# A change to a kernel

A Trainium2 kernel in raw Bass. Each change is traced through the code before it is run; then its result is given, and at the end why.

## The inputs

From the reference program:

~~~python
kernel_name = 'mk_perceiver_d1_seqx_r2_65d08a'
~~~

The reference program's inputs, by name, type and shape:

~~~text
x: float32 [16, 64, 512]
ctx_1024: float32 [16, 1601, 512]
L0_xattn_Wq: float32 [512, 512]
L0_xattn_bq: float32 [512]
L0_xattn_Wk: float32 [512, 512]
L0_xattn_bk: float32 [512]
L0_xattn_Wv: float32 [512, 512]
L0_xattn_bv: float32 [512]
L0_attn_Wq: float32 [64, 512]
L0_attn_Wk: float32 [64, 512]
L0_attn_Wphi: float32 [64]
L0_attn_Wy_w: float32 [512, 512]
L0_attn_Wy_b: float32 [512]
L0_attn_We_w: float32 [512, 64]
L0_attn_We_b: float32 [512]
L0_ffn_gate_weight: float32 [8, 512]
L0_ffn_e_score_correction_bias: float32 [8]
L0_ffn_gate_proj: float32 [8, 256, 512]
L0_ffn_up_proj: float32 [8, 256, 512]
L0_ffn_down_proj: float32 [8, 512, 256]
~~~

## The kernel

This version passes the check below. Parts that the changes do not touch are left out, as marked.

~~~python
from contextlib import ExitStack
import concourse.bass as bass
from concourse import mybir
F32 = mybir.dt.float32
F32R = mybir.dt.float32r
I32 = mybir.dt.int32
ALU = mybir.AluOpType
ACT = mybir.ActivationFunctionType
AX = mybir.AxisListType
ds = bass.ds
LN_EPS = 1e-5
EPS_RHO = 1e-8
# ... lines 13 to 15 left out
P = 128
def perceiver_kernel(nc, x, ctx, ctx_t, wq, bq, wk, bk, wv_t, bv, wqk_t, wphi, wy_t, wy_b, we_t, we_b,
# ... lines 18 to 21 left out
    E, _, I2 = gu_t.shape
    I = I2 // 2
    KD = D // P
    NP = B * SQ // P
# ... lines 26 to 29 left out
    TAIL = SK - (NT - 1) * P
    GROUPS = [(0, 4), (4, 7), (7, 10), (10, 13)]
    RING = 10
# ... lines 33 to 39 stand in the diff
    STRIP = P // 4
    STAGE = ((0, 8), (8, 20))
    WHOLE = (5, 8)
# ... lines 43 to 50 left out
    FIRST_B = LOADS.index(STAGE[1][0])
    NGU, NDN = 8, 7
# ... lines 53 to 63 left out
    with ExitStack() as stack:
        base = (nc.sbuf_base + 63) // 64 * 64
        cursor = [base]
        def place(name, shape, dt=F32, at=None):
            n = 4
            for s in shape[1:]:
                n *= s
            where = cursor[0] if at is None else at
            if at is None:
                cursor[0] += (n + 31) // 32 * 32
            return nc.alloc_sbuf_tensor_at(name, shape, dt, offset=where)
# ... lines 75 to 131 left out
        gu_hi = [place(f"gu_hi{j}", [P, KD, I2], F32R, at=at_plane + 8192 * j) for j in range(2)]
        gu_lo = [place(f"gu_lo{j}", [P, KD, I2], F32R, at=at) for j, at in enumerate(
                 [at_keys, at_keys + 8192, at_vals, at_vals + 8192, at_vals + 16384] + [at_proj + 8192 * j for j in (1, 2, 3)])]
        xt_hi = [place("xt_hi0", [P, KD, P], F32R, at=at_vals + 32768), place("xt_hi1", [P, KD, P], F32R, at=at_proj)]
# ... lines 136 to 147 left out
        h_sb = place("h_sb", [P, I], at=at_probs + 1024)
        ht = [place(f"ht{j}", [P, I // P, P], at=at_probs + 2048 + 1024 * j) for j in range(2)]
        beat = place("beat", [P, 4, E, E], at=at_probs + 4096)
# ... lines 151 to 157 stand in the diff
        x3t_probs = place("x3t3", [P, KD, P], at=at_probs_t)
        o_sb = [place(f"o_sb{j}", [P, D], at=at_probs_t + 2048 * j) for j in range(2)]
        at_x_in = cursor[0]
# ... lines 161 to 166 left out
        xt_lo = [nt_lo, nt_hi]
# ... lines 168 to 173 left out
        mask = place("mask", [P, 2, NP, E])
        small = {"score": place("score", [P, NP * E])}
# ... lines 176 to 207 left out
        small["masked0"] = place("masked0", [P, 4 * E])
        for name, n in (("ones", 2), ("bq_c", KD), ("bk_c", KD), ("kbias", KD), ("cq", NP), ("c0", 1), ("phi_c", 1),
                        ("low_rows", 16), ("minus_low", 1), ("eps_ln", 1), ("eps_rho", 1), ("mx", NCH), ("mx1", 1), ("smax", 1), ("ebias", 1),
                        ("sums", NCH), ("ssum", 1), ("rinv", 1), ("st3", 6 * NP), ("mv3", 2 * NP), ("sd3", NP), ("rs3", NP), ("st1", 6 * NP), ("mv1", 2 * NP), ("sd1", NP),
                        ("rs1", NP), ("st2", 6), ("mv2", 2), ("sd2", 1), ("rs2", 1), ("mx16", 8), ("den", 1),
                        ("den1", 1), ("rden", 1)):
# ... lines 214 to 220 stand in the diff
        gate_sb = place("gate_sb", [P, KD, E])
        row_i = place("row_i", [P, NTILE], I32)
        token_i = place("token_i", [P, NTILE], I32)
        expert_i = place("expert_i", [P, len(LOADS)], I32)
        w12 = place("w12", [P, 2 * NP])
        last_grid = place("last_grid", [P, 2 * NP, 4], at=at_probs + 4096)
# ... lines 227 to 233 stand in the diff
        assert at_late[0] <= late_end, at_late[0] - late_end
        assert cursor[0] <= nc.sbuf_usable_end, cursor[0]
        ps = stack.enter_context(nc.psum_tensor("ps", [P, 8, 512], F32))
        TRA, TRB, OUT, ACC = 4, 5, 6, 7
        def sem(name):
            return stack.enter_context(nc.semaphore(name))
# ... lines 240 to 246 left out
        gu_in = [sem(f"gu_in{j}") for j in range(NGU)]
# ... lines 248 to 256 left out
        pool_const, bk_rep_ok, phi_ok, bwe_ok, vec_const = (sem("pool_const"), sem("bk_rep_ok"), sem("phi_ok"),
# ... lines 258 to 278 left out
            sem("z_ok"), sem("relu_ok"), sem("root_ok"), sem("s16_mm"), sem("s16_max"),
            sem("s16_sub"), sem("s16_exp"), sem("ex_hi_ok"), sem("ex_parts_ok"))
# ... lines 281 to 287 stand in the diff
            sem("logit_mm"), sem("score_ok"), sem("gate_step"), sem("picked_ok"), sem("count_mm"),
            sem("counts_ok"), sem("expert_ok"), sem("w12_ok"), sem("restored"))
        xt_tr, gu_mm, silu_ok, h_ok, h_tr, ht_ok, down_mm, o_ok, y_ok = (
            sem("xt_tr"), sem("gu_mm"), sem("silu_ok"), sem("h_ok"), sem("h_tr"),
# ... lines 292 to 294 left out
        GU, XT, HT, O = 0, 1, 2, 3
        COUNT_BANK = (XT, ACC)
        LOGIT_BANK = (OUT, GU, TRB)
        IDS_BANK = (GU, OUT)
        SPREAD = [ACC, 1, 2, 3]
        SIXTH_SPREAD = [0, 1, 2, 3]
        X3_BANK = [ACC, TRB, ACC, TRA, GU, XT, ACC, TRA]
# ... lines 302 to 339 left out
        def _(sp):
# ... lines 341 to 407 left out
            def load_gu(n, e):
                if n >= NGU:
                    sp.wait_ge(gu_mm, LOADS[n - NGU] + 1)
# ... lines 411 to 416 left out
                sp.dma_start(gu_raw[n % NGU][:], gu_t[ds(e, 1)].rearrange("e (p k) n -> p (e k) n", p=P)
                             ).then_inc(gu_in[n % NGU], 16)
# ... lines 419 to 433 left out
            def store_rows(t):
                sp.wait_ge(y_ok, SUM_ORDER.index(t) + 1)
# ... lines 436 to 477 left out
        def _(pool):
            pool.memset(ident[:], 0.0).then_inc(pool_const, 1)
            pool.memset(sel_f[:], 0.0).then_inc(pool_const, 1)
            pool.memset(ex_t[:], 0.0).then_inc(pool_const, 1)
            pool.memset(ew_t[:], 0.0).then_inc(pool_const, 1)
            pool.memset(phi_sel[:], 0.0).then_inc(pool_const, 1)
            pool.memset(small["before"][:], 1.0).then_inc(pool_const, 1)
            pool.memset(small["low_rows"][:], 0.0).then_inc(pool_const, 1)
            pool.wait_ge(pool_const, 7)
            pool.affine_select(out=ident[:], in_=ident[:], compare_op=ALU.not_equal, fill=1.0, base=0,
                               pattern=[[-1, P]], channel_multiplier=1).then_inc(pool_const, 1)
            bf = small["before"][:, :].rearrange("p (e f) -> p e f", e=E)
            pool.affine_select(out=bf, in_=bf, compare_op=ALU.is_gt, fill=0.0, base=0,
                               pattern=[[1, E], [-1, E]], channel_multiplier=0).then_inc(pool_const, 1)
            for low in range(2):
                if low:
                    pool.wait_ge(pool_const, 11)
                for b in range(BP):
                    v = sel_f[:, :, b * A:(b + 1) * A].rearrange("p (g j) a -> p g j a", j=4)
                    pool.affine_select(out=v, in_=v, compare_op=ALU.not_equal, fill=1.0, base=-b - LOW * low,
                                       pattern=[[-2, 2], [-32, 4], [0, A]], channel_multiplier=1
                                       ).then_inc(pool_const, 1)
            v = small["low_rows"][:, :].rearrange("p (j r) -> p j r", j=4)
            pool.affine_select(out=v, in_=v, compare_op=ALU.not_equal, fill=-1.0, base=-LOW,
                               pattern=[[-32, 4], [-1, 4]], channel_multiplier=1).then_inc(pool_const, 1)
# ... lines 503 to 511 stand in the diff
                if not (isinstance(p, int) and p == 0):
                    wait_apart(pool, scored, p * NCH)
# ... lines 514 to 524 left out
            pool.iota(small["iota_p"][:], [[1, HALF]], base=0, channel_multiplier=0,
                      allow_small_or_imprecise_dtypes=True).then_inc(plan_const, 1)
            pool.iota(small["half_at"][:], [[HALF, 24]], base=0, channel_multiplier=0,
                      allow_small_or_imprecise_dtypes=True).then_inc(plan_const, 1)
            pool.iota(small["chunk_at"][:], [[P, E + 1]], base=0, channel_multiplier=0,
                      allow_small_or_imprecise_dtypes=True).then_inc(plan_const, 1)
            pool.iota(small["dump_at"][:], [[HALF, 2 * NTILE]], base=DUMP, channel_multiplier=1,
                      allow_small_or_imprecise_dtypes=True).then_inc(plan_const, 1)
            for g in range(2):
                pool.iota(small[f"token_id{g}"][:], [[NP * P, 2], [P, NP]], base=-DUMP - P * STAGE[g][0], channel_multiplier=1,
                          allow_small_or_imprecise_dtypes=True).then_inc(plan_const, 1)
            wanted = small["wanted"][:, :].rearrange("p (n s) -> p n s", s=2)
            for g in range(2):
                first, tiles, whole = (0, FIRST_B)[g], STAGE[g][1] - STAGE[g][0], WHOLE[g]
                pool.iota(wanted[:, first:first + whole, 0], [[1, whole]], base=0, channel_multiplier=0,
                          allow_small_or_imprecise_dtypes=True).then_inc(plan_const, 1)
                pool.iota(wanted[:, first:first + whole, 1], [[-2, whole]], base=2 * tiles - 1, channel_multiplier=0,
                          allow_small_or_imprecise_dtypes=True).then_inc(plan_const, 1)
                split = 2 * (tiles - whole)
                pool.iota(wanted[:, first + whole:first + whole + split, 0].rearrange("p (n s) -> p n s", s=2),
                          [[1, tiles - whole], [0, 2]], base=whole, channel_multiplier=0,
                          allow_small_or_imprecise_dtypes=True).then_inc(plan_const, 1)
                pool.iota(wanted[:, first + whole:first + whole + split, 1], [[-1, split]], base=split - 1, channel_multiplier=0,
                          allow_small_or_imprecise_dtypes=True).then_inc(plan_const, 1)
# ... lines 549 to 569 left out
            pool.iota(token_no[:], [[1, NP * P]], base=0, channel_multiplier=0,
                      allow_small_or_imprecise_dtypes=True).then_inc(plan_const, 1)
# ... lines 572 to 595 left out
        def _(act):
            for k in range(KD):
                act.dma_start(wk_sb[:, k, :], wk[k * P:(k + 1) * P, :]).then_inc(wqk_in[k], 16)
                if k == 0:
                    act.dma_start(small["bq_c"][:], bq).then_inc(bias_in, 16)
                    act.dma_start(small["bk_c"][:], bk).then_inc(bias_in, 16)
# ... lines 602 to 604 left out
            act.dma_start(small["gbias"][:], gate_bias.partition_broadcast(P)).then_inc(small_in, 16)
# ... lines 606 to 611 left out
            def root_of_var(out_ap, var_ap, done):
                act.activation(out_ap, var_ap, ACT.Sqrt, bias=small["eps_ln"][:, 0:1]).then_inc(done, 1)
# ... lines 614 to 637 left out
            act.wait_ge(pool_const, POOL_CONSTS)
# ... lines 639 to 666 left out
            def root_half(p, h):
# ... lines 668 to 672 left out
                act.activation(v, v, ACT.Sqrt, bias=small["eps_rho"][:, 0:1]).then_inc(root_ok, 1)
# ... lines 674 to 680 left out
            def exp_pairwise(p):
                act.wait_ge(s16_sub, p + 1)
                act.activation(ex[:], ex[:], ACT.Exp).then_inc(s16_exp, 1)
                act.wait_ge(s16_exp, p + 1)
                act.copy(ex_hi[:], ex[:]).then_inc(ex_hi_ok, 1)
# ... lines 686 to 704 left out
            def copy_x(i):
                act.wait_ge(xt_tr, i + 1)
                if i == 0:
                    act.wait_ge(pv_done, NP * 4)
                if i == 1:
                    act.wait_ge(vproj, NP)
                if i >= 2:
                    act.wait_ge(gu_mm, i - 1)
                into = xt_hi if i in PARTED else xt_f
                act.copy(into[i % 2][:], ps[:, XT, :].rearrange("p (k n) -> p k n", k=KD)).then_inc(xt_f_ok, 1)
            def high_gu(i):
                n = loads_of(i)[0]
                act.wait_ge(gu_in[n % NGU], 16 * (n // NGU + 1))
                act.wait_ge(gu_mm, i - 1)
                for h in range(2):
                    k = slice(2 * h, 2 * h + 2)
                    act.copy(gu_hi[i % 2][:, k, :], gu_raw[n % NGU][:, k, :]).then_inc(wsplit_hi, 1)
            def silu(i):
                act.wait_ge(gu_mm, i + 1)
                if i:
                    act.wait_ge(h_ok, i)
                act.activation(silu_sb[:], ps[:, GU, 0:I], ACT.Silu).then_inc(silu_ok, 1)
            def copy_ht(i):
                act.wait_ge(h_tr, i + 1)
                if i >= 2:
                    act.wait_ge(down_mm, i - 1)
                act.copy(ht[i % 2][:], ps[:, HT, 0:I].rearrange("p (n q) -> p n q", q=P)).then_inc(ht_ok, 1)
            def evict_o(i):
                act.wait_ge(down_mm, i + 1)
                if i >= 2:
                    act.wait_ge(o_out[i % 2], 16 * (i // 2))
                act.copy(o_sb[i % 2][:], ps[:, O, :]).then_inc(o_ok, 1)
# ... lines 737 to 777 left out
            exp_pairwise(6)
            copy_o_t(7)
            root2(7)
            copy_norm_t(7)
            copy_vy(7)
# ... lines 783 to 815 stand in the diff
            silu(6)
# ... lines 817 to 824 stand in the diff
            evict_o(7)
            high_gu(9)
            for i in range(8, NTILE):
                silu(i)
                if i + 1 < NTILE:
                    copy_x(i + 1)
                if 8 < i < NTILE - 1:
                    evict_o(i - 1)
                copy_ht(i)
# ... lines 834 to 842 left out
        def _(dve):
# ... lines 844 to 862 left out
            def apply1(h):
# ... lines 864 to 867 left out
                for t in range(4 * h, 4 * h + 4):
                    dve.tensor_scalar(rows3[:, t, :], rows3[:, t, :], sm["mv1"][:, 2 * t:2 * t + 1],
                                      sm["rs1"][:, t:t + 1], ALU.subtract, ALU.mult).then_inc(ln1_ok, 1)
# ... lines 871 to 874 left out
            def low_x1(t):
# ... lines 876 to 878 left out
                dve.tensor_tensor(lo[:, :, at], ps[:, OUT + t % 2, :].rearrange("p (k n) -> p k n", k=KD),
                                  hi[:, :, at].bitcast(F32), ALU.subtract).then_inc(turned_lo, 1)
# ... lines 881 to 914 left out
            dve.tensor_tensor(wv_lo[:], wv_raw[:], wv_hi[:].bitcast(F32), ALU.subtract).then_inc(wsplit_lo, 1)
            dve.wait_ge(wsplit_hi, 2)
            dve.tensor_tensor(wy_lo[:], wy_raw[:], wy_hi[:].bitcast(F32), ALU.subtract).then_inc(wsplit_lo, 1)
            dve.wait_ge(small_in, 16 * 10)
            dve.wait_ge(pool_const, POOL_CONSTS)
            dve.reduce_sum(sm["minus_low"][:], sm["low_rows"][:], AX.X).then_inc(vec_const, 1)
# ... lines 921 to 928 left out
            def chunk_max(p, c):
                dve.wait_ge(scored, p * NCH + c + 1)
                dve.reduce_max(sm["mx"][:, c:c + 1], ps[:, c, 0:width(c)], AX.X).then_inc(max_step, 1)
            def row_max(p):
                dve.wait_ge(max_step, p * 6 + 4)
                dve.reduce_max(sm["mx1"][:], sm["mx"][:], AX.X).then_inc(max_step, 1)
# ... lines 935 to 948 left out
            def finish_pair(p):
# ... lines 950 to 958 left out
                dve.bn_stats(sm["st3"][:, ds(p * 6, 6)], row(p)).then_inc(st3_ok, 1)
            def low_norm_t(p):
                dve.wait_ge(n_hi, p + 1)
                dve.tensor_tensor(nt_lo[:], ps[:, TRA, :].rearrange("p (k n) -> p k n", k=KD),
                                  nt_hi[:].bitcast(F32), ALU.subtract).then_inc(n_lo, 1)
# ... lines 964 to 990 left out
            def copy_probs_t(p, groups):
                for g in groups:
                    lo, hi = GROUPS[g]
# ... lines 994 to 1004 stand in the diff
            def low_o_t(p):
                dve.wait_ge(o_hi, p + 1)
                dve.tensor_tensor(nt_lo[:], ps[:, TRA, :].rearrange("p (k n) -> p k n", k=KD),
                                  nt_hi[:].bitcast(F32), ALU.subtract).then_inc(o_lo, 1)
            def pairwise_softmax(p):
                dve.wait_ge(s16_mm, p + 1)
                v = ps[:, TRB, :].rearrange("p (i j) -> p i j", j=SQ)
                dve.reduce_max(sm["mx16"][:], v, AX.X).then_inc(s16_max, 1)
                dve.wait_ge(s16_max, p + 1)
                dve.tensor_tensor(ex[:, :].rearrange("p (i j) -> p i j", j=SQ), v,
                                  sm["mx16"][:, :].unsqueeze(2).to_broadcast([P, 8, SQ]), ALU.subtract
# ... lines 1016 to 1046 left out
            def products(p, lo, hi):
                for c in range(lo, hi):
                    dve.wait_ge(spread, p * NC8 + c + 1)
                    v = plane[:, c * 512:(c + 1) * 512]
                    dve.scalar_tensor_tensor(out=v, in0=v, scalar=-ROOT_EPS_RHO, in1=ps[:, spread_bank(p, c), :],
                                             op0=ALU.add, op1=ALU.mult).then_inc(prod, 1)
            def sum_products(p, half):
                dve.wait_ge(prod, p * NC8 + (half + 1) * NC8 // 2)
                h = SQ // 2
                dve.reduce_sum(ew[:, half * h:(half + 1) * h],
                               plane[:, half * h * SQ:(half + 1) * h * SQ].rearrange("p (i j) -> p i j", j=SQ),
                               AX.X).then_inc(ew_red, 1)
# ... lines 1059 to 1063 left out
            def stats3(lo, hi):
                dve.wait_ge(st3_ok, hi)
# ... lines 1066 to 1071 left out
            def apply3(t):
                dve.wait_ge(x2_ok, t + 1)
                dve.tensor_scalar(rows3[:, t, :], rows3[:, t, :], sm["mv3"][:, 2 * t:2 * t + 1],
                                  sm["rs3"][:, t:t + 1], ALU.subtract, ALU.mult).then_inc(ln3_ok, 1)
# ... lines 1076 to 1082 left out
            def link(ins):
                ins.then_inc(gate_step, 1)
                steps[0] += 1
                dve.wait_ge(gate_step, steps[0])
# ... lines 1087 to 1100 left out
            def pick_groups(g):
# ... lines 1102 to 1110 left out
                dve.wait_ge(pool_const, GATE_CONSTS)
                link(dve.tensor_tensor(sm[f"choice{s}"][:, 0:n].rearrange("p (t e) -> p t e", e=E), score,
                                       sm["gbias"][:, :].unsqueeze(1).to_broadcast([P, T, E]), ALU.add))
# ... lines 1114 to 1117 left out
                link(dve.tensor_tensor(masked[:, 0:n].rearrange("p (t e) -> p t e", e=2), pairs_of,
                                       sm[f"gmask{s}"][:, 0:T * G].unsqueeze(2).to_broadcast([P, T * G, 2]), ALU.mult))
            def pick_experts(g):
                lo, hi = SETS[g]
                n = (hi - lo) * E
                s = min(g, 1)
                picked = sm["picked"][:, lo * E:hi * E]
                if g == 0:
# ... lines 1126 to 1146 stand in the diff
                sums = sm["base_m"][:, :].rearrange("p (s e f) -> p s e f", s=2, e=E)
                parts = sm["parts"][:, :].rearrange("p (s e) -> p s e", s=2)
                link(dve.tensor_tensor(sums, parts.unsqueeze(2).to_broadcast([P, 2, E, E]),
                                       sm["before"][:, :].rearrange("p (e f) -> p e f", e=E).unsqueeze(1).to_broadcast([P, 2, E, E]),
                                       ALU.mult))
                link(dve.reduce_sum(sm["base"][:, :].rearrange("p (s e) -> p s e", s=2), sums, AX.X))
            def start_slots(g, T):
# ... lines 1154 to 1157 left out
                dve.tensor_tensor(sm["after"][:], sm["base"][:, 0:E], sm["parts"][:, 0:E], ALU.add)
                dve.tensor_scalar(sm["top"][:], sm["base"][:, E:2 * E], -float(HALF), float(HALF * (n - 1)), ALU.mult, ALU.add)
                dve.scalar_tensor_tensor(out=single, in0=sm["parts"][:, 0:E].unsqueeze(1).to_broadcast([P, T, E]),
                                         scalar=float(P), in1=pos, op0=ALU.mult, op1=ALU.is_le)
                link(dve.scalar_tensor_tensor(out=slot_e, in0=sm["base"][:, 0:E].unsqueeze(1).to_broadcast([P, T, E]),
                                              scalar=float(P), in1=pos, op0=ALU.mult, op1=ALU.add))
# ... lines 1164 to 1169 left out
            def experts(g):
                lo, hi = ((0, FIRST_B), (FIRST_B, len(LOADS)))[g]
                m = hi - lo
                started = sm["started"][:, 0:m * 2 * E].rearrange("p (n s e) -> p n s e", s=2, e=E)
                if g == 0:
                    link(dve.tensor_scalar(sm["base"][:, E:2 * E], sm["base"][:, E:2 * E], sm["room"][:, 0:1], None, ALU.min))
                base = sm["base"][:, :].rearrange("p (s e) -> p s e", s=2)
                wanted = sm["wanted"][:, :].rearrange("p (n s) -> p n s", s=2)[:, lo:hi, :]
                link(dve.tensor_tensor(started, base.unsqueeze(1).to_broadcast([P, m, 2, E]),
                                       wanted.unsqueeze(3).to_broadcast([P, m, 2, E]), ALU.is_le))
                link(dve.reduce_sum(sm["expert_f"][:, 0:m], sm["started"][:, 0:m * 2 * E].rearrange("p (n s) -> p n s", s=2 * E),
                                    AX.X))
                link(dve.tensor_scalar(sm["expert_n"][:, 0:m], sm["expert_f"][:, 0:m], -1.0, None, ALU.add))
                dve.tensor_scalar(expert_i[:, lo:hi], sm["expert_n"][:, 0:m], E - 1, None, ALU.bitwise_and).then_inc(expert_ok, 1)
            def by_token(g, name):
                return sm[name][:, :].rearrange("p (w t) -> p w t", w=2)[:, :, 0:(NA, NP)[g]]
# ... lines 1186 to 1191 stand in the diff
                dve.tensor_tensor(by_token(g, "value"), by_token(g, f"token_id{g}"), by_token(g, "slot"), ALU.subtract)
                link(dve.tensor_copy(by_token(g, "slot_i"), by_token(g, "slot")))
                link(dve.tensor_scalar(by_token(g, "within"), by_token(g, "slot_i"), HALF - 1, None, ALU.bitwise_and))
                for t in range(0, T, 2) if g == 0 else (NA,):
                    ins = dve.tensor_tensor(one_hot[:, :, t:t + 2, :],
                                            sm["iota_p"][:, :].unsqueeze(1).unsqueeze(1).to_broadcast([P, 2, 2, HALF]),
                                            by_token(g, "within")[:, :, t:t + 2].unsqueeze(3).to_broadcast([P, 2, 2, HALF]), ALU.is_equal)
                ins.then_inc(one_hot_ok, 1)
            def mark_grid(g):
                T = (NA, NP)[g]
                n = 2 * (STAGE[g][1] - STAGE[g][0])
                link(dve.tensor_tensor(by_token(g, "start_of"), by_token(g, "slot"), by_token(g, "within"), ALU.subtract))
                grid = sm["grid"][:, 0:2 * T * n].rearrange("p (w t i) -> p w t i", w=2, i=n)
                spot = sm["spot"][:, 0:2 * T * n].rearrange("p (w t i) -> p w t i", w=2, i=n)
                for w in range(2):
                    ins = dve.tensor_tensor(spot[:, w], sm["half_at"][:, 0:n].unsqueeze(1).to_broadcast([P, T, n]),
                                            by_token(g, "start_of")[:, w].unsqueeze(2).to_broadcast([P, T, n]), ALU.is_equal)
# ... lines 1209 to 1259 left out
            def plan_rest():
# ... lines 1261 to 1263 left out
                dve.tensor_tensor(sm["pos"][:, NA * E:(NP + 1) * E].rearrange("p (t e) -> p t e", e=E),
                                  ps[:, COUNT_BANK[1], 0:3 * E].rearrange("p (t e) -> p t e", e=E),
                                  sm["shift"][:, :].unsqueeze(1).to_broadcast([P, 3, E]), ALU.add).then_inc(counts_ok, 1)
# ... lines 1267 to 1277 left out
            def take_ids(g):
                lo, hi = STAGE[g]
                dump = sm["dump_at"][:, :].rearrange("p (i h) -> p i h", h=2)
                dve.wait_ge(ids_mm, g + 1)
                for h in range(2):
                    ins = dve.tensor_tensor(row_i[h * HALF:(h + 1) * HALF, lo:hi],
                                            ps[0:HALF, IDS_BANK[g], 0:2 * (hi - lo)].rearrange("p (i h) -> p i h", h=2)[:, :, h],
                                            dump[0:HALF, lo:hi, h], ALU.add)
                link(ins)
                dve.tensor_scalar(token_i[:, lo:hi], row_i[:, lo:hi], NP * P - 1, None, ALU.bitwise_and).then_inc(ids_ok, 1)
            def weigh():
# ... lines 1289 to 1293 left out
                link(dve.scalar_tensor_tensor(out=sm["wsum"][:], in0=sm["s12"][:, 0:NP], scalar=EPS_TOPK,
                                              in1=sm["s12"][:, NP:2 * NP], op0=ALU.add, op1=ALU.add))
                link(dve.reciprocal(sm["winv"][:], sm["wsum"][:]))
                dve.tensor_tensor(w12[:, :].rearrange("p (w t) -> p w t", w=2),
                                  sm["s12"][:, :].rearrange("p (w t) -> p w t", w=2),
                                  sm["winv"][:, :].unsqueeze(1).to_broadcast([P, 2, NP]), ALU.mult).then_inc(w12_ok, 1)
            def gated(i):
                dve.wait_ge(silu_ok, i + 1)
                if i:
                    dve.wait_ge(h_tr, i)
                dve.tensor_tensor(h_sb[:], silu_sb[:], ps[:, GU, I:2 * I], ALU.mult).then_inc(h_ok, 1)
            def low_gu(i):
                n = loads_of(i)[0]
                for h in range(2):
                    k = slice(2 * h, 2 * h + 2)
                    dve.wait_ge(wsplit_hi, 2 + parted_done(i - 1, 2) + h + 1)
                    dve.tensor_tensor(gu_lo[n % NGU][:, k, :], gu_raw[n % NGU][:, k, :], gu_hi[i % 2][:, k, :].bitcast(F32),
                                      ALU.subtract).then_inc(wsplit_lo, 1)
            def low_x(i):
                dve.wait_ge(xt_f_ok, i + 1)
                dve.wait_ge(gu_mm, i - 1)
                dve.tensor_tensor(xt_lo[i % 2][:], ps[:, XT, :].rearrange("p (k n) -> p k n", k=KD),
                                  xt_hi[i % 2][:].bitcast(F32), ALU.subtract).then_inc(turned_lo, 1)
            def prepare_last():
# ... lines 1318 to 1329 left out
                for j in range(2):
                    dve.tensor_scalar(hits[j][:], token_no[:], last_token[:, j:j + 1], None, ALU.is_equal).then_inc(last_ok, 1)
# ... lines 1332 to 1338 left out
            def weigh_late(j):
# ... lines 1340 to 1343 left out
                dve.scalar_tensor_tensor(out=late_lo[j][:], in0=ps[:, O, :], scalar=row_w[:, j:j + 1],
                                         in1=late_hi[j][:].bitcast(F32), op0=ALU.mult, op1=ALU.subtract).then_inc(o_ok, 1)
# ... lines 1346 to 1354 left out
            def add_sums(t):
                dve.wait_ge(down_mm, NTILE + SUM_ORDER.index(t) + 1)
                if t in DVE_PICKS:
                    dve.wait_ge(restored, NP + 2 * DVE_PICKS.index(t) + 2)
                if t in POOL_PICKS:
                    dve.wait_ge(x_added, NP + 2 * POOL_PICKS.index(t) + 2)
                r = rows3[:, t, :]
                dve.tensor_tensor(r, ps[:, SUM_BANK[t], :], r, ALU.add).then_inc(y_ok, 1)
            def both(t, pairwise, ending):
# ... lines 1364 to 1401 left out
                    parts_of_ex(t - 1)
                if pairwise:
# ... lines 1404 to 1409 stand in the diff
                    products(t - 1, 4, 6)
                low_o_t(t)
                if pairwise:
                    products(t - 1, 6, NC8)
# ... lines 1414 to 1443 left out
            relu_half(6, 1)
            pick_experts(0)
# ... lines 1446 to 1514 stand in the diff
                gated(i)
                if i + 1 in PARTED:
# ... lines 1517 to 1538 left out
        def _(pe):
# ... lines 1540 to 1576 left out
            pe.wait_ge(pool_const, POOL_CONSTS)
# ... lines 1578 to 1603 left out
            def scores(p, chunks):
                if 0 in chunks:
                    pe.wait_ge(q_ready, p + 1)
                for c in chunks:
# ... lines 1608 to 1614 left out
                    else:
                        pe.wait_ge(prod, p * NC8 - 2 * NC8 + c + 5)
# ... lines 1617 to 1622 left out
            def first_part(p):
                pe.wait_ge(ex_t_ok, p + 1)
                if last_pair(p):
                    pe.wait_ge(prod, NP * NC8)
                pe.matmul(ps[:, TRB, 0:2], ex_t[:], small["ones"][:], start=True, stop=True).then_inc(den_mm, 1)
                if not (isinstance(p, int) and p == NP - 1):
                    pe.wait_ge(attended_ok, p + 2)
                pe.wait_ge(vy_ok, p + 1)
                pe.matmul(ps[:, OUT, :], ex_t[:], vy[:], start=True, stop=False)
# ... lines 1632 to 1652 left out
            def values_y(p, lo, hi):
                if lo == 0:
                    pe.wait_ge(n_lo, p + 1)
                    pe.wait_ge(x1_ok, p + 1)
                    if isinstance(p, int) and p == NP - 3:
                        pe.wait_ge(x3_f, 3)
                    if isinstance(p, int) and p == 0:
                        pe.wait_ge(wsplit_lo, 2)
                for k in range(lo, hi):
                    ins = split3(pe, ps[:, ACC, :], nt_hi[:, k, :], nt_lo[:, k, :], wy_hi[:, k, :], wy_lo[:, k, :],
                                 k == 0, k == KD - 1)
                if hi == KD:
                    ins.then_inc(vy_mm, 1)
# ... lines 1666 to 1711 left out
            def pairwise_scores(p):
                if isinstance(p, int) and p == 0:
                    pe.wait_ge(phi_ok, 8)
                if not (isinstance(p, int) and p == NP - 1):
                    pe.wait_ge(pt_act, p * 2 + 4)
                for c in range(NC8):
                    if c % 4 == 0:
                        pe.wait_ge(root_ok, p * 2 + c // 4 + 1)
                    j = c % 4
                    ins = pe.matmul(ps[32 * j:32 * j + 32, TRB, :], phi_sel[:, c // 4, :],
                                    plane[:, c * 512:(c + 1) * 512], start=(c < 4), stop=(c >= 4))
                ins.then_inc(s16_mm, 1)
            def project(p):
# ... lines 1725 to 1727 left out
                else:
                    pe.wait_ge(vy_ok, p)
                    if not last_pair(p):
                        pe.wait_ge(prod, p * NC8 - NC8 + 5)
# ... lines 1732 to 1738 left out
            def turn_ex(p):
                pe.wait_ge(s16_exp, p + 1)
                for m in range(4):
                    ins = pe.transpose(ps[:, TRB, m * P:(m + 1) * P], ex[:, m * P:(m + 1) * P], ident[:])
                ins.then_inc(ex_tr, 1)
            def spread_ex(p, lo, hi):
                if lo == 0:
                    pe.wait_ge(ex_parts_ok, p + 1)
                    if last_pair(p):
                        pe.wait_ge(vy_ok, NP)
                        pe.wait_ge(x2_ok, NP - 1)
                        pe.wait_ge(ex_t_ok, NP)
                    else:
                        pe.wait_ge(vy_ok, p + 1)
                        pe.wait_ge(exp_done, p * NCH + 2 * NCH)
                if isinstance(p, int) and p == 0:
                    pe.wait_ge(sel_ok, 1)
                if isinstance(p, int) and p == NP - 2:
                    pe.wait_ge(counts_ok, 1)
                    if lo >= 4:
                        pe.wait_ge(ids_ok, 1)
                for c in range(lo, hi):
                    if c >= 4:
                        pe.wait_ge(prod, p * NC8 + c - 4 + 1)
                    strip = slice(c % 4 * STRIP, (c % 4 + 1) * STRIP)
                    pe.matmul(ps[:, spread_bank(p, c), :], sel[strip, c, :], ex_parts[strip, :], start=True, stop=True
                              ).then_inc(spread, 1)
            def turn_x3(t):
                pe.wait_ge(ln3_ok, t + 1)
                free, count = {0: (x1_ok, NP - 2), 1: (den_ok, 2 * NP - 6), 2: (x3_f, 1), 3: (n_lo, NP - 2),
                               4: (exp_done, NP * NCH), 5: (exp_done, NP * NCH), 6: (prod, NP * NC8), 7: (prod, NP * NC8)}[t]
                pe.wait_ge(free, count)
# ... lines 1771 to 1786 left out
            def count(g):
                lo, hi = ((0, NA), (NA, NP))[g]
                T = hi - lo
                picked = small["picked"][:, lo * E:(hi + 1) * E]
                pe.wait_ge(picked_ok, g + 2)
                pe.wait_ge(x3_f, (NA, NP - 1)[g])
                pe.matmul(ps[:, COUNT_BANK[g], 0:(T + 1) * E], lower[:], picked, start=True, stop=False)
                for t in range(T):
                    ins = pe.matmul(ps[:, COUNT_BANK[g], (t + 1) * E:(T + 1) * E].rearrange(
                                        "p (u e) -> p u e", e=E), ones_sq[:],
                                    picked[:, t * E:(t + 1) * E].unsqueeze(1).to_broadcast([P, T - t, E]),
                                    start=False, stop=(t == T - 1))
                ins.then_inc(count_mm, 1)
            def ids(g):
                T = (NA, NP)[g]
                n = 2 * (STAGE[g][1] - STAGE[g][0])
                pe.wait_ge(one_hot_ok, g + 1)
                pe.wait_ge(grid_ok, g + 1)
                if g == 0:
                    pe.wait_ge(score_ok, 2)
                    pe.wait_ge(prod, (NP - 2) * NC8 + 1)
                else:
                    pe.wait_ge(tmp_ok, NP)
                grid = small["grid"][:, 0:2 * T * n].rearrange("p (n i) -> p n i", i=n)
                for t in range(T):
                    for w in range(2):
                        ins = pe.matmul(ps[0:HALF, IDS_BANK[g], 0:n], one_hot[:, w, t, :], grid[:, w * T + t, :],
                                        start=(t == 0 and w == 0), stop=(t == T - 1 and w == 1))
                ins.then_inc(ids_mm, 1)
            def turn_x(i):
                pe.wait_ge(xg_in[i % 4], 16 * (i // 4 + 1))
                if i == 0:
                    pe.wait_ge(prod, (NP - 2) * NC8 + 6)
                else:
                    pe.wait_ge(xt_f_ok, i)
                if i - 1 in PARTED:
                    pe.wait_ge(turned_lo, NP + parted_done(i - 1))
                for k in range(KD):
# ... lines 1825 to 1831 stand in the diff
                    pe.wait_ge(gu_in[n % NGU], 16 * (n // NGU + 1))
                if i:
                    pe.wait_ge(h_ok, i)
# ... lines 1835 to 1859 stand in the diff
                    pe.wait_ge(ht_ok, i)
                else:
                    pe.wait_ge(prod, NP * NC8 - NC8)
                for n in range(2):
                    ins = pe.transpose(ps[:, HT, n * P:(n + 1) * P],
                                       h_sb[:, :].rearrange("p (q n) -> p n q", n=2)[:, n, :], ident[:])
                ins.then_inc(h_tr, 1)
            def down(i):
                pe.wait_ge(ht_ok, i + 1)
                loads = loads_of(i)
                for n in loads:
                    pe.wait_ge(dn_in[n % NDN], 16 * (n // NDN + 1))
                if i:
                    pe.wait_ge(o_ok, i)
                rows_each = P // len(loads)
                for k in range(I // P):
                    for j, n in enumerate(loads):
                        at = slice(j * rows_each, (j + 1) * rows_each)
                        ins = pe.matmul(ps[at, O, :], ht[i % 2][:, k, at], dn_raw[n % NDN][:, k, :], start=(k == 0),
                                        stop=(k == I // P - 1))
                ins.then_inc(down_mm, 1)
# ... lines 1881 to 1937 left out
            values_y(6, 0, KD)
# ... lines 1939 to 1946 left out
            pairwise_scores(6)
            attend(7, 2)
            turn_ex(6)
            attend(7, 3, (GROUPS[3][0], GROUPS[3][0] + 1))
            count(0)
            spread_ex(6, 0, 4)
            attend(7, 3, (GROUPS[3][0] + 1, NT))
# ... lines 1954 to 1964 stand in the diff
            turn_h(0)
            gate_up(1)
# ... lines 1967 to 2006 stand in the diff
            down(7)
            def weights_of_rows():
# ... lines 2009 to 2090 left out
~~~

## The check

Each version is built for the chip and then run in the instruction-level simulator with its race detector on. The run must end, and the outputs must be finite and agree with the reference within bounds. A version can fail by a data race, a semaphore race, a deadlock, NaN or inf, wrong values, a read of memory that it has not written, or a refusal by the build. The simulator fills memory that was never written with NaN and refuses most reads of bytes that still belong to an earlier tile. The race detector takes semaphore waits and drains, with what follows from them, as order. Queue order serves between TensorE's matmuls and transposes, except in the row-tile case below; on another engine it does not order a compute instruction's write after an earlier compute instruction's read, whatever the distance. It also counts as data races, when nothing orders them, two engines on one PSUM bank and 32-partition quadrant, reads included; two matmuls from different row tiles of one tiling mode into one bank and quadrant; and two Pool instructions in which different Q7 cores both read or both write the same 16 partitions, the cores being counted from each operand's start partition. A wait on an engine's compute instruction covers its earlier compute instructions. Most reads of SBUF or PSUM bytes last written under another tensor's name are refused, padding included.

## Change 1, to the kernel above

~~~diff
--- before.py
+++ after.py
@@ -33,7 +33,7 @@
     NC8 = SQ * SQ // 512
     LOW = 8
     POOL_CONSTS = 14
-    GATE_CONSTS = POOL_CONSTS + 5
+    GATE_CONSTS = POOL_CONSTS + 4
     SETS = ((0, 4), (4, 6), (6, 8))
     NA = 6
     HALF = P // 2
@@ -151,7 +151,7 @@
         tie = place("tie", [P, 4, E, E], at=at_probs + 5120)
         early = {}
         for j, (name, n) in enumerate((("choice0", 4 * E), ("kept0", 4 * E), ("rank0", 4 * E), ("grp0", 4 * E // 2),
-                                       ("grank0", 4 * E // 2), ("gmask0", 4 * E // 2), ("index0", 4 * E), ("higher0", 4))):
+                                       ("grank0", 4 * E // 2), ("gmask0", 4 * E // 2))):
             early[name] = place(name, [P, n], at=at_probs + 128 * j)
         at_probs_t = cursor[0]
         probs_t = place("probs_t", [P, NT, P])
@@ -214,7 +214,6 @@
             small[name] = place(name, [P, n])
         small["gbias"] = place("gbias", [P, E])
         small["before"] = place("before", [P, E * E])
-        small["expert_no"] = place("expert_no", [P, E])
         small["picked"] = place("picked", [P, (NP + 1) * E])
         lower = place("lower", [P, P])
         ones_sq = place("ones_sq", [P, P])
@@ -227,7 +226,7 @@
         row_w = place("row_w", [P, 2], at=at_probs + 4096 + 256)
         last_token = place("last_token", [P, 2], at=at_probs + 4096 + 288)
         for name, n in (("choice1", 2 * E), ("grp1", E), ("grank1", E), ("gmask1", E), ("kept1", 2 * E), ("rank1", 2 * E),
-                        ("index1", 2 * E), ("higher1", 2), ("s12", 2 * NP), ("wsum", NP), ("winv", NP),
+                        ("s12", 2 * NP), ("wsum", NP), ("winv", NP),
                         ("score_m", 2 * NP * E)):
             small[name] = place(name, [P, n], at=at_late[0])
             at_late[0] += (n * 4 + 31) // 32 * 32
@@ -281,7 +280,7 @@
         ex_tr, ex_t_ok, spread, prod, ew_red, ew_ok, den_mm, den_ok, rden_ok, part_mm, tmp_ok, x2_ok = (
             sem("ex_tr"), sem("ex_t_ok"), sem("spread"), sem("prod"), sem("ew_red"), sem("ew_ok"), sem("den_mm"),
             sem("den_ok"), sem("rden_ok"), sem("part_mm"), sem("tmp_ok"), sem("x2_ok"))
-        st3_ok = sem("st3_ok")
+        st3_ok, mask_ok = sem("st3_ok"), sem("mask_ok")
         ln3_stat, ln3_sd, ln3_rs, ln3_ok, x3_tr, x3_f = (sem("ln3_stat"), sem("ln3_sd"), sem("ln3_rs"), sem("ln3_ok"),
                                                          sem("x3_tr"), sem("x3_f"))
         logit_mm, score_ok, gate_step, picked_ok, count_mm, counts_ok, expert_ok, w12_ok, restored = (
@@ -503,9 +502,7 @@
             pool.memset(lower[:], 1.0).then_inc(pool_const, 1)
             pool.memset(ones_sq[:], 1.0).then_inc(pool_const, 1)
             pool.memset(small["picked"][:], 0.0).then_inc(pool_const, 1)
-            pool.iota(small["expert_no"][:], [[1, E]], base=0, channel_multiplier=0,
-                      allow_small_or_imprecise_dtypes=True).then_inc(pool_const, 1)
-            pool.wait_ge(pool_const, POOL_CONSTS + 4)
+            pool.wait_ge(pool_const, POOL_CONSTS + 3)
             pool.affine_select(out=lower[:], in_=lower[:], compare_op=ALU.is_gt, fill=0.0, base=0,
                                pattern=[[1, P]], channel_multiplier=-1).then_inc(pool_const, 1)
             def pair_inputs(p):
@@ -783,33 +780,33 @@
             copy_x(0)
             silu(0)
             copy_x(1)
+            copy_ht(0)
             relu_first(7)
+            silu(1)
+            copy_x(2)
             root_half(7, 0)
-            copy_ht(0)
             root_half(7, 1)
             root3(6, 7)
-            copy_x(2)
-            silu(1)
-            exp_pairwise(7)
+            copy_ht(1)
             evict_o(0)
-            copy_ht(1)
             silu(2)
             copy_x(3)
+            exp_pairwise(7)
             evict_o(1)
             copy_ht(2)
+            silu(3)
             copy_x(4)
-            silu(3)
             evict_o(2)
+            copy_ht(3)
+            silu(4)
+            copy_x(5)
+            evict_o(3)
             copy_x3(6)
-            copy_ht(3)
+            copy_ht(4)
             root3(7, 8)
-            silu(4)
+            silu(5)
             copy_x3(7)
             gate_score(2)
-            copy_x(5)
-            evict_o(3)
-            copy_ht(4)
-            silu(5)
             copy_x(6)
             evict_o(4)
             copy_ht(5)
@@ -817,8 +814,8 @@
             copy_x(7)
             evict_o(5)
             copy_ht(6)
+            silu(7)
             high_gu(8)
-            silu(7)
             evict_o(6)
             copy_ht(7)
             copy_x(8)
@@ -994,11 +991,12 @@
                     dve.wait_ge(probs_tr, p * 4 + g + 1)
                     dve.tensor_copy(probs_t[:, lo:hi, :],
                                     ps[:, TRA, 0:(hi - lo) * P].rearrange("p (k n) -> p k n", n=P)).then_inc(pt_dve, 1)
-            def normalise(p):
+            def inverse_sum(p):
                 dve.wait_ge(exp_done, p * NCH + NCH)
                 dve.reduce_sum(sm["ssum"][:], sm["sums"][:], AX.X).then_inc(rinv_step, 1)
                 dve.wait_ge(rinv_step, p * 2 + 1)
                 dve.reciprocal(sm["rinv"][:], sm["ssum"][:]).then_inc(rinv_step, 1)
+            def normalise(p):
                 dve.wait_ge(rinv_step, p * 2 + 2)
                 dve.wait_ge(pv_done, p * 4 + 4)
                 dve.tensor_scalar(norm[:], ps[:, OUT, :], sm["rinv"][:, 0:1], None, ALU.mult).then_inc(attended_ok, 1)
@@ -1126,21 +1124,9 @@
                     dve.wait_ge(probs_tr, NP * 4)
                 beaten(g, f"rank{s}", ("masked0", "kept1")[s], E)
                 dve.tensor_scalar(picked, sm[f"rank{s}"][:, 0:n], 2.0, None, ALU.is_lt).then_inc(picked_ok, 1)
-            def mark_higher(g):
-                lo, hi = SETS[g]
-                T = hi - lo
-                n = T * E
-                s = min(g, 1)
-                picked = sm["picked"][:, lo * E:hi * E]
-                dve.wait_ge(picked_ok, g + 1)
-                index = sm[f"index{s}"][:, 0:n].rearrange("p (t e) -> p t e", e=E)
-                link(dve.tensor_tensor(index, picked.rearrange("p (t e) -> p t e", e=E),
-                                       sm["expert_no"][:, :].unsqueeze(1).to_broadcast([P, T, E]), ALU.mult))
-                link(dve.reduce_max(sm[f"higher{s}"][:, 0:T], index, AX.X))
-                link(dve.tensor_tensor(mask[:, 1, lo:hi, :], index,
-                                       sm[f"higher{s}"][:, 0:T].unsqueeze(2).to_broadcast([P, T, E]), ALU.is_equal))
-                link(dve.tensor_tensor(mask[:, 0, lo:hi, :], picked.rearrange("p (t e) -> p t e", e=E), mask[:, 1, lo:hi, :],
-                                       ALU.subtract))
+                for w in range(2):
+                    dve.tensor_scalar(mask[:, w, lo:hi, :].rearrange("p t e -> p (t e)"), sm[f"rank{s}"][:, 0:n], float(w), None,
+                                      ALU.is_equal).then_inc(mask_ok, 1)
             def by_expert(v, n):
                 return v.rearrange("p (t e) -> p t e", e=E)[:, 0:n, :]
             def bases():
@@ -1186,6 +1172,7 @@
             def mark_rows(g):
                 T = (NA, NP)[g]
                 slot_m = sm["slot_m"][:, 0:2 * T * E].rearrange("p (w t e) -> p w t e", w=2, e=E)
+                dve.wait_ge(mask_ok, (4, 6)[g])
                 link(dve.tensor_tensor(slot_m, by_expert(sm["slot_e"][:, :], T).unsqueeze(1).to_broadcast([P, 2, T, E]),
                                        mask[:, :, 0:T, :], ALU.mult))
                 link(dve.reduce_sum(by_token(g, "slot"), slot_m, AX.X))
@@ -1404,6 +1391,7 @@
                     gather_ex_t(t - 1)
                 if pairwise:
                     products(t - 1, 0, 4)
+                inverse_sum(t)
                 normalise(t)
                 if pairwise:
                     sum_products(t - 1, 0)
@@ -1446,69 +1434,64 @@
             pick_groups(1)
             pairwise_softmax(6)
             pick_experts(1)
+            inverse_sum(7)
             parts_of_ex(6)
             measure_full()
             fill_full()
-            mark_higher(0)
-            mark_higher(1)
+            normalise(7)
             mark_rows(0)
-            normalise(7)
+            low_o_t(7)
             mark_grid(0)
-            products(6, 0, 2)
-            low_o_t(7)
             gather_ex_t(6)
-            experts(0)
             add_x(7)
             stats2(7)
+            take_ids(0)
             norm2(7)
-            take_ids(0)
-            products(6, 2, 4)
             denominators(6)
+            experts(0)
             low_norm_t(7)
             copy_qk(7)
-            products(6, 4, 6)
+            products(6, 0, NC8)
             sum_products(6, 0)
             sum_half(7, 0)
-            products(6, 6, NC8)
             gated(0)
             sum_products(6, 1)
             place_sums(6)
+            gated(1)
             sum_half(7, 1)
             relu_half(7, 1)
             finish_pair(6)
             stats3(6, 7)
-            gated(1)
             inverse3(6, 7, 3)
             apply3(6)
             keep_left()
+            gated(2)
             pairwise_softmax(7)
             parts_of_ex(7)
             gather_ex_t(7)
-            products(7, 0, 4)
-            gated(2)
-            products(7, 4, NC8)
+            products(7, 0, 6)
+            gated(3)
+            products(7, 6, NC8)
             sum_products(7, 0)
             sum_products(7, 1)
             place_sums(7)
             denominators(7)
-            gated(3)
+            gated(4)
             finish_pair(7)
             stats3(7, 8)
             inverse3(7, 8, 4)
             apply3(7)
-            gated(4)
+            gated(5)
             pick_groups(2)
             pick_experts(2)
-            mark_higher(2)
-            gated(5)
+            gated(6)
             plan_rest()
             mark_rows(1)
             mark_grid(1)
             experts(1)
-            gated(6)
             take_ids(1)
+            gated(7)
             low_gu(8)
-            gated(7)
             low_x(8)
             low_gu(9)
             for i in range(8, NTILE):
@@ -1825,7 +1808,7 @@
                     ins = pe.transpose(ps[:, XT, k * P:(k + 1) * P],
                                        xg[i % 4][:, :].rearrange("p (q k) -> p k q", k=KD)[:, k, :], ident[:])
                 ins.then_inc(xt_tr, 1)
-            def gate_up(i):
+            def gate_up(i, lo=0, hi=KD):
                 pe.wait_ge(xt_f_ok, i + 1)
                 loads = loads_of(i)
                 for n in loads:
@@ -1835,25 +1818,26 @@
                 else:
                     pe.wait_ge(ids_ok, 1)
                 if i in PARTED:
-                    hi, lo, w_hi, w_lo = xt_hi[i % 2], xt_lo[i % 2], gu_hi[i % 2], gu_lo[loads[0] % NGU]
+                    x_hi, x_lo, w_hi, w_lo = xt_hi[i % 2], xt_lo[i % 2], gu_hi[i % 2], gu_lo[loads[0] % NGU]
                     pe.wait_ge(wsplit_hi, 2 + parted_done(i, 2))
                     for k in range(KD):
-                        pe.matmul(ps[:, GU, :], hi[:, k, :], w_hi[:, k, :], start=(k == 0), stop=False)
+                        pe.matmul(ps[:, GU, :], x_hi[:, k, :], w_hi[:, k, :], start=(k == 0), stop=False)
                     pe.wait_ge(turned_lo, NP + parted_done(i))
                     for k in range(KD):
-                        pe.matmul(ps[:, GU, :], lo[:, k, :], w_hi[:, k, :], start=False, stop=False)
+                        pe.matmul(ps[:, GU, :], x_lo[:, k, :], w_hi[:, k, :], start=False, stop=False)
                     pe.wait_ge(wsplit_lo, 2 + parted_done(i, 2))
                     for k in range(KD):
-                        ins = pe.matmul(ps[:, GU, :], hi[:, k, :], w_lo[:, k, :], start=False, stop=(k == KD - 1))
+                        ins = pe.matmul(ps[:, GU, :], x_hi[:, k, :], w_lo[:, k, :], start=False, stop=(k == KD - 1))
                     ins.then_inc(gu_mm, 1)
                     return
                 rows_each = P // len(loads)
-                for k in range(KD):
+                for k in range(lo, hi):
                     for j, n in enumerate(loads):
                         at = slice(j * rows_each, (j + 1) * rows_each)
                         ins = pe.matmul(ps[at, GU, :], xt_f[i % 2][:, k, at], gu_raw[n % NGU][:, k, :], start=(k == 0),
                                         stop=(k == KD - 1))
-                ins.then_inc(gu_mm, 1)
+                if hi == KD:
+                    ins.then_inc(gu_mm, 1)
             def turn_h(i):
                 pe.wait_ge(h_ok, i + 1)
                 if i:
@@ -1954,11 +1938,11 @@
             turn_attended(7)
             project(7)
             ids(0)
+            first_part(6)
             norm_t(7)
-            first_part(6)
             pairwise_qk(7)
+            values_y(7, 0, KD)
             spread_ex(6, 4, NC8)
-            values_y(7, 0, KD)
             turn_x(0)
             gate_up(0)
             turn_x(1)
@@ -1967,40 +1951,41 @@
             second_part(6)
             turn_x(2)
             down(0)
-            pairwise_scores(7)
             turn_h(1)
             gate_up(2)
-            turn_ex(7)
-            spread_ex(7, 0, 4)
+            pairwise_scores(7)
             turn_x(3)
             down(1)
+            turn_h(2)
+            turn_ex(7)
+            gate_up(3, 0, 2)
+            spread_ex(7, 0, 4)
+            gate_up(3, 2, KD)
+            turn_x(4)
             spread_ex(7, 4, NC8)
-            turn_h(2)
-            gate_up(3)
-            turn_x(4)
             down(2)
+            turn_h(3)
+            gate_up(4)
             first_part(7)
             turn_x3(6)
+            turn_x(5)
+            down(3)
             second_part(7)
-            turn_h(3)
-            gate_up(4)
+            turn_h(4)
+            gate_up(5)
             turn_x3(7)
             logits(6)
             logits(7)
-            turn_x(5)
-            down(3)
-            turn_h(4)
-            gate_up(5)
-            count(1)
             turn_x(6)
             down(4)
             turn_h(5)
             gate_up(6)
-            ids(1)
+            count(1)
             turn_x(7)
             down(5)
             turn_h(6)
             gate_up(7)
+            ids(1)
             down(6)
             turn_h(7)
             turn_x(8)
~~~

### Trace

1. Hunks in the diff's order.
- `GATE_CONSTS` goes from `POOL_CONSTS + 5` to `+ 4`.
- `index0`, `higher0`, `index1`, `higher1` and `expert_no` lose their SBUF places; later places move down.
- A semaphore `mask_ok` is added.
- Pool loses the `expert_no` iota, and its wait becomes `POOL_CONSTS + 3`.
- The ACT tail is reordered: `copy_ht`, `silu`, `copy_x`, `exp_pairwise(7)`, `evict_o`, `copy_x3`, `high_gu(8)`.
- `normalise` is split into `inverse_sum` (`ssum`, `rinv`, `rinv_step`) and the rest.
- `mark_higher` goes away. `pick_experts` writes `mask[:, w, lo:hi, :]` from `rank`, and `mark_rows` waits on `mask_ok`.
- `both` calls `inverse_sum(t)`.
- The DVE tail is reordered: `inverse_sum(7)`, `normalise(7)`, `low_o_t(7)`, `take_ids(0)`, `experts(0)`, `products(6, ...)`, the `gated` calls.
- `gate_up` gets `lo`, `hi`, and its parted operands are renamed `x_hi`, `x_lo`.
- The PE tail is reordered: `first_part(6)`, `values_y(7)`, `pairwise_scores(7)`, `spread_ex(7, ...)`, `count(1)`, `ids(1)` and others.

2. Pool constants. Seven memsets, two selects (ident, before), four selects in the `low` loop (the wait at 11 after 9 fixes BP at 2) and the `low_rows` select make 14. Then `lower`, `ones_sq` and `picked` make 17, which is the new wait, and the `lower` select makes 18, which is the new `GATE_CONSTS`. The numbers match `POOL_CONSTS = 14`. No printed line still reads `expert_no`.

3. Mask from rank: are the bytes written before they are read, and are the values right? `picked` is `rank < 2`, so ranks 0 and 1 are the two picks, and `is_equal` with 0.0 and 1.0 gives one mask each. The old mask ordered the two picks by expert index, the new one by rank. `weigh` adds both weights in `wsum`, so the order of the two does not matter there. Each of the three `pick_experts` calls adds 2 to `mask_ok`, giving 2, 4, 6; `mark_rows(0)` waits 4 and `mark_rows(1)` waits 6. The operands are SBUF on DVE with one immediate, which is legal. The body of `beaten` is left out, so uniqueness of the ranks rests on the old `picked` already giving two per token.

4. Is `rank1`, read by the mask writes for g = 1, overwritten by g = 2 without order? The `link` calls of `mark_rows(0)` lie between, and a wait on a DVE instruction covers its earlier ones. Those two reads are ordered before the write.

5. `inverse_sum(7)` waits `exp_done` at 8·NCH. `pick_experts(0)` already contains `dve.wait_ge(probs_tr, NP * 4)`, which needs pair 7's transposed probabilities, hence its exps. So the wait is met from earlier work. The reduce for pair 7 writes `ssum` after `rinv_step` 14 was awaited in `normalise(6)`. The reciprocal writes `rinv` after the wait for 15, an increment by a DVE instruction that follows the read in `normalise(6)`. Both orders hold.

6. `normalise(7)` before `mark_rows(0)`: it waits `pv_done` 32, from the `attend(7, 3, ...)` calls on PE. Before the last of these, PE needs `count(0)` (`picked_ok` 2) and `spread_ex(6, 0, 4)` (`ex_parts_ok` 7, `counts_ok` 1). `parts_of_ex(6)` and both `pick_experts` calls are ahead of it on DVE. The first `counts_ok` increment is in left-out lines, where `measure_full` or `fill_full` is the likely home. No printed line makes this wait depend on `mark_rows(0)`.

7. The moved products. In the old DVE tail `products(6, 0, 2)` stood right after `mark_grid(0)`, and `products(6, 2, 4)` right after `take_ids(0)`. In the new tail the order is `mark_rows(0)`, `low_o_t(7)`, `mark_grid(0)`, `gather_ex_t(6)`, `add_x(7)`, `stats2(7)`, `take_ids(0)`, `norm2(7)`, `denominators(6)`, `experts(0)`, `low_norm_t(7)`, `copy_qk(7)`, `products(6, 0, NC8)`. Does anything ahead of `products(6, ...)` need its increments of `prod`?

8. Values of `prod`. Each of the NC8 products of a pair adds 1, by `.then_inc(prod, 1)`. `spread_ex` waits `p * NC8 + c - 4 + 1`, so pair p owns counts p·NC8 + 1 to (p + 1)·NC8. The tail's last pair is 7, so NP = 8 and NP − 2 = 6. Pairs 0 to 5 bring `prod` to 6·NC8 and no further. The old tail called `products(6, ...)` over 0–2, 2–4, 4–6 and 6–NC8, so all of pair 6's products are in the printed tail and none hides in the left-out lines.

9. PE `ids(0)` is unchanged and reads:
`pe.wait_ge(score_ok, 2)`, `pe.wait_ge(prod, (NP - 2) * NC8 + 1)`.
This is 6·NC8 + 1, pair 6's first product. The wait guards `IDS_BANK[0]` = GU = bank 0. PE reaches it after `project(7)`, and its matmuls are what raise `ids_mm` to 1.

10. DVE `take_ids(0)` does `dve.wait_ge(ids_mm, g + 1)`, that is `ids_mm >= 1`. `ids_mm` is first incremented at the end of `ids(0)`. The circle is: DVE stands in `take_ids(0)` for `ids_mm` 1; PE stands in `ids(0)` for `prod` 6·NC8 + 1; the instruction giving that count is in `products(6, 0, NC8)`, queued on DVE behind `take_ids(0)`. In the old order the count was reached by `products(6, 0, 2)` ahead of `take_ids(0)`.

11. Can another path raise `prod` or pass the wait? `products` is its one printed incrementer, and its next call is the blocked one. If DVE stops earlier, at `add_x(7)` or `stats2(7)`, the products are blocked just the same. The circle does not depend on timing.

12. Remaining places, briefly. `gate_up(3, 0, 2)` followed by `gate_up(3, 2, KD)` keeps `start=(k == 0)` and adds to `gu_mm` once, under `hi == KD`. Between the halves `spread_ex(7, 0, 4)` writes its spread banks; if one were bank 0, the open accumulation would be spoiled, but `spread_bank` is left out. The rename to `x_hi`, `x_lo` prevents a clash with the new parameters. `gate_up(0)` waits `ids_ok` 1, which follows `take_ids(0)`, so the expert stage never starts.

13. Weighing. The constants, mask and softmax split hold on the printed lines; the bank during the split `gate_up(3)` stays unseen and is never reached. The cycle of steps 9 and 10 is certain on every schedule and lies before all the reordered expert work. The forecast is a deadlock between PE at `ids(0)` and DVE at `take_ids(0)`.

Verdict before the run: it deadlocks (chance of passing: 2 in 100).

### Result

The version deadlocked.

~~~text
DeadlockException: Deadlock detected!
simulate(): machine quiescent with 55 timeline(s) still parked — deadlock:
  core 0 I-1167: parked on SemWait { wait: SyncWait { sync_type: semaphore, id: 146, ant_name: Some("ids_ok"), wait_mode: sem_ge_imm, wait_value: Some(1), wait_reg: None }, receive_overhead_ns: 8 }
  core 0 I-1569: parked on SemWait { wait: SyncWait { sync_type: semaphore, id: 199, ant_name: Some("n_tr"), wait_mode: sem_ge_imm, wait_value: Some(8), wait_reg: None }, receive_overhead_ns: 8 }
  core 0 I-2675: parked on SemWait { wait: SyncWait { sync_type: semaphore, id: 145, ant_name: Some("ids_mm"), wait_mode: sem_ge_imm, wait_value: Some(1), wait_reg: None }, receive_overhead_ns: 7 }
[cut]
~~~

## Trying a fix

Steps 9 and 10 found this fault: `ids_mm` 1 in the message is the wait of `take_ids(0)`, and `ids_ok` 1 lies behind it. The guard of `ids(0)` must stay, so pair 6's first four products move ahead of `take_ids(0)`. The message is cut before PE's `prod` wait.

~~~diff
--- before.py
+++ after.py
@@ -1446,4 +1446,5 @@
             add_x(7)
             stats2(7)
+            products(6, 0, 4)
             take_ids(0)
             norm2(7)
@@ -1452,5 +1453,5 @@
             low_norm_t(7)
             copy_qk(7)
-            products(6, 0, NC8)
+            products(6, 4, NC8)
             sum_products(6, 0)
             sum_half(7, 0)
~~~

PE issues `spread_ex(6, 0, 4)` before `ids(0)`, so the four products can finish and open its wait. DVE had already reached `take_ids(0)`, so nothing ahead of them blocks. Pair 6 still adds NC8 counts in the same order. The remaining risk lies in what the deadlock hid: the reordered tails, chiefly the spread banks inside the split `gate_up(3)` and the left-out waits of `pairwise_qk(7)`. That leaves a pass likely but not sure. Chance of passing: 66 in 100.

The patched version passed the check.

The run confirms that the first four products, placed ahead of `take_ids(0)`, open the wait of `ids(0)`, and that the reordered tails pass the check; the patched version was not run on a chip. The patch cures the fault. The awaited count needs just the first product, so by the printed waits the other three could stay behind. What it gives up is the unbroken `products(6, 0, NC8)`, with four products now ahead of `take_ids(0)`.

## Why change 1 failed

The rule is that an engine parked on a wait cannot reach an increment queued behind it. Before the change, `products(6, 0, 2)` stood ahead of `take_ids(0)` on DVE and gave PE its count in time. The code settles the circle, and the Trainium skill's page on debugging hangs names an unsatisfiable set of semaphore waits as a cause of kernel hangs. A chip would hang too (not run).

The trace in hindsight. The forecast was right. Steps 9 and 10 decided it and hold. Step 6 guessed that `measure_full` or `fill_full` gives the first `counts_ok`, and steps 3 and 12 rested on the left-out `beaten` and `spread_bank`. The inference in step 3 is too weak: two picks per token do not make the ranks unique, since two experts that both had rank 0 would be two picks as well. The patched version keeps `gate_up(3, 0, 2)`, `spread_ex(7, 0, 4)` and the mask from rank, so those doubts close for the check, though not for a chip.

To carry over. When calls are reordered on one engine's queue, list each semaphore count that another engine awaits before it can supply a wait now placed earlier, and check that, where the reordered queue gives that count, the instruction giving it still precedes that wait.
